# A change to a kernel

A Trainium2 kernel in raw Bass. Each change is traced through the code before it is run; then its result is given, and at the end why.

## The inputs

From the reference program:

~~~python
kernel_name = 'mk_seq_preln_d1_jaxref_r4_f6ece6'
~~~

The reference program's inputs, by name, type and shape:

~~~text
L0_attn_x: float32 [2, 2048, 256]
L0_attn_W1q: float32 [256, 256]
L0_attn_b1q: float32 [256]
L0_attn_W2q: float32 [256, 256]
L0_attn_b2q: float32 [256]
L0_attn_W1k: float32 [256, 256]
L0_attn_b1k: float32 [256]
L0_attn_W2k: float32 [256, 256]
L0_attn_b2k: float32 [256]
L0_attn_W1v: float32 [256, 256]
L0_attn_b1v: float32 [256]
L0_attn_W2v: float32 [256, 256]
L0_attn_b2v: float32 [256]
L0_attn_ln_w: float32 [256]
L0_attn_ln_b: float32 [256]
L0_ffn_tile_sigs: float32 [8, 32]
L0_ffn_W: float32 [8, 256, 256]
L0_ffn_b: float32 [8, 256]
~~~

## The kernel

This version passes the check below. Parts that the changes do not touch are left out, as marked.

~~~python
from contextlib import ExitStack
import concourse.bass as bass
from concourse import mybir
F32 = mybir.dt.float32
F32R = mybir.dt.float32r
I32 = mybir.dt.int32
ALU = mybir.AluOpType
ACT = mybir.ActivationFunctionType
AX_X = mybir.AxisListType.X
P = 128
NB = 2
T = 2048
C = 256
KC = C // P
GT = 512
CH = GT // P
PER = T // GT
STEPS = NB * PER
LAST = STEPS - 1
NT = 8
DP = 32
LOW = 32
EPS = 1e-5
# ... lines 24 to 34 stand in the diff
SPLITS = PER * CH - 1
ROUTED = 25
def mk_seq_kernel(nc, x, w1, w2, bias_cols, rows3, sigs2, ffn_w, ffn_b, pe, out):
    sorted_rows = nc.dram_tensor("sorted_rows", [SLOTS * P, ROW], F32, kind="Internal").ap()
    slot_rows = sorted_rows.rearrange("(n p) d -> n p d", p=P)
    x_gbp = x.rearrange("b (g c p) d -> b g p c d", p=P, c=CH)
    out_rows = out.rearrange("b s d -> (b s) d")
    with ExitStack() as ctx:
        def sb(name, shape, dt=F32):
            return ctx.enter_context(nc.sbuf_tensor(name, shape, dt))
        def ps(name):
            return ctx.enter_context(nc.psum_tensor(name, [P, 512], F32))
        def sem(name):
            return ctx.enter_context(nc.semaphore(name))
        w_stage = sb("w_stage", [P, 6, KC, C])
        w_sp = sb("w_sp", [P, 6, 2, KC, C], F32R)
        wf = sb("wf", [P, NT, 2, KC * C], F32R)
        b_cols = sb("b_cols", [P, 5, KC])
        b1c = b_cols[:, 0:3]
        b2c = b_cols[:, 3:5]
        row_stage = sb("row_stage", [P, 3, C])
        lnw_row, lnb_row, b2v_row = [row_stage[:, i] for i in range(3)]
        warm = sb("warm", [P, 1])
        ident = sb("ident", [P, P])
        tril = sb("tril", [P, P])
        half = sb("half", [P, CH])
        xt = [sb(f"xt{i}", [P, CH, C]) for i in range(2)]
        xres = [sb(f"xres{i}", [P, CH, ROW]) for i in range(2)]
# ... lines 63 to 70 left out
        k32 = sb("k32", [P, KC, GT])
        v32 = sb("v32", [P, CH, C])
        sc32 = sb("sc32", [P, GT])
        xnT = sb("xnT", [P, 2, KC, GT], F32R)
        qT = sb("qT", [P, 2, KC, GT], F32R)
        kT = sb("kT", [P, 2, KC, GT], F32R)
# ... lines 77 to 79 left out
        state = sb("state", [P, 2, KC * C], F32R)
        cen = sb("cen", [P, CH, C])
        st2 = sb("st2", [P, CH, 6])
        mv2 = sb("mv2", [P, CH, 2])
        ve2 = sb("ve2", [P, CH])
        rs2 = sb("rs2", [P, CH])
        st3 = sb("st3", [P, CH, 6])
        mv3 = sb("mv3", [P, CH, 2])
        ve3 = sb("ve3", [P, CH])
        nm3 = sb("nm3", [P, CH])
# ... lines 90 to 93 left out
        w_ps = ps("w_ps")
# ... lines 95 to 125 left out
        k_hi = sem("k_hi")
        k_lo = sem("k_lo")
# ... lines 128 to 143 left out
        var2 = sem("var2")
        rstd2 = sem("rstd2")
        x1_made = sem("x1_made")
        stat3 = sem("stat3")
        aggr3 = sem("aggr3")
        var3 = sem("var3")
        rstd3 = sem("rstd3")
        shift3 = sem("shift3")
        row_out = [sem(f"row_out{i}") for i in range(2)]
        sgn = sb("sgn", [2 * DP, 2, NT])
        sgn_r = sb("sgn_r", [2 * DP, NT], F32R)
        sig_in = sb("sig_in", [2 * DP, NT])
        bias_raw = [sb(f"bias_raw{i}", [LOW + 1, C]) for i in range(2)]
        bias_hl = sb("bias_hl", [P, NT * C], F32R)
        ones_r = sb("ones_r", [P, P], F32R)
        blank = sb("blank", [P, ROW])
# ... lines 160 to 162 left out
        def carve(*dims):
# ... lines 164 to 167 left out
            assert carved[0] <= 4 * KC * C
# ... lines 169 to 171 left out
        rsc = carve(NT, NJ)
        req = carve(NT, NJ)
        rcand = carve(NT, NJ)
        onehot = carve(NT, NJ)
        ranks = carve(2, NT, NJ)
        incl = carve(NT, NJ)
        before = carve(NT, NJ)
        place = carve(NT, NJ)
        slot_t = carve(NT, NJ)
        blk_gt = carve(NT, NJ)
        past = carve(NSLOT, NT)
# ... lines 183 to 187 left out
        revt = sb("revt", [P, NT, NJ])
        keep = sb("keep", [P, NT, NJ])
        blk_edge = sb("blk_edge", [P, NT, NJ])
        slot_no = sb("slot_no", [P, NSLOT, NT])
        keep8 = sb("keep8", [P, NT])
        sums8 = sb("sums8", [P, 3, NT])
        nblk, ends, starts = [sums8[:, i] for i in range(3)]
        tile_f = sb("tile_f", [P, NSLOT])
        tile_i = sb("tile_i", [1, NSLOT], I32)
# ... lines 197 to 202 left out
        H_ROWS = 6 * GT // ROW
        T_ROWS = 12 * GT // ROW
        ALL_ROWS = H_ROWS + T_ROWS
        REUSED = SLOTS - ALL_ROWS
        in_hT = sb("slot_rows", [P, T_ROWS, ROW])
        def row_buf(n):
            i = n % ALL_ROWS
            if i < H_ROWS:
                return in_h32[:, i * ROW:i * ROW + ROW]
# ... lines 212 to 218 left out
        def y_bank(n):
            return [ring[2], w_ps][n % 2] if n < NSLOT else [o_ps[0], ring[2], o_ps[1], w_ps][n % 4]
# ... lines 221 to 226 left out
        rv = sem("rv")
        rp = sem("rp")
        wf_t = sem("wf_t")
        wf_hi = sem("wf_hi")
        wf_lo = sem("wf_lo")
# ... lines 232 to 240 left out
        y_ps = sem("y_ps")
# ... lines 242 to 247 left out
        def cols(c):
            return slice(c * P, (c + 1) * P)
# ... lines 250 to 256 left out
        def _(sp):
# ... lines 258 to 278 left out
            for s in range(LAST):
# ... lines 280 to 283 left out
                if s + 2 < NT:
# ... lines 285 to 295 left out
            sp.wait_ge(fill, FILLS * LAST + 14)
            for n in range(H_ROWS, NSLOT):
# ... lines 298 to 300 left out
            for n in range(NSLOT, SLOTS):
# ... lines 302 to 305 left out
        def _(te):
            def mm3(o, lhs, rhs, start=True, stop=True, check=False):
                n = len(lhs)
                for k in range(n):
                    for i, (a, c) in enumerate(SPLIT):
                        last = te.matmul(o, lhs[k][a], rhs[k][c], start=start and k == 0 and i == 0,
                                         stop=stop and k == n - 1 and i == 2, skip_group_check=check)
                return last
            def wpair(m, k, n0, n1):
                return [w_sp[:, m, a, k, n0:n1] for a in range(2)]
            def front_transposes(s, first):
                te.wait_ge(xn_done, s + 1)
                for k in range(KC):
                    if not first:
                        te.wait_ge(v_sum if k else ktok_lo, 2 * s)
# ... lines 321 to 328 stand in the diff
                        te.wait_ge(w_lo, m // 2 + 1)
                    for k in range(KC):
                        if m == 0:
                            te.wait_ge(xnT_lo, 2 * s + 1 + k)
                        last = mm3(ring[(2 + m) % 3][:, :], [wpair(m // 2, k, m % 2 * P, m % 2 * P + P)],
                                   [[xnT[:, a, k, :] for a in range(2)]], start=k == 0, stop=k == KC - 1)
                    last.then_inc(fill, 1)
            def front_qk(s, which, first):
# ... lines 337 to 340 left out
                for j in (2 * which, 2 * which + 1):
# ... lines 342 to 345 left out
                    mm3(ring[(8 + j) % 3][:, :], [wpair(3 + which, k, j % 2 * P, j % 2 * P + P) for k in range(KC)],
                        [[hT[:, 2 * which + k, a, :] for a in range(2)] for k in range(KC)]).then_inc(fill, 1)
            def front_v(s, first):
# ... lines 349 to 352 left out
                for j in range(2):
# ... lines 354 to 357 left out
                    for c in (2 * j, 2 * j + 1):
                        last = mm3(ring[j][:, c % 2 * C:c % 2 * C + C],
                                   [[hT[:, 4 + k, a, cols(c)] for a in range(2)] for k in range(KC)],
                                   [wpair(5, k, 0, C) for k in range(KC)])
                    last.then_inc(fill, 1)
            def front_scores(s):
                te.wait_ge(q_lo, 2 * s + 2)
                te.wait_ge(k_lo, 2 * s + 2)
                if s:
                    te.wait_ge(sc_mask, s)
                for c in range(CH):
                    last = mm3(sc_ps[:, cols(c)], [[kT[:, a, k, cols(c)] for a in range(2)] for k in range(KC)],
                               [[qT[:, a, k, cols(c)] for a in range(2)] for k in range(KC)])
                last.then_inc(scores, 1)
            def front_ktok(s):
                for n in range(2):
# ... lines 374 to 377 left out
                    for i in range(4):
                        last = te.transpose(ring[(14 + n) % 3][:, cols(i)], k32[:, i % 2, cols(2 * n + i // 2)],
                                            ident[:, :])
                    last.then_inc(fill, 1)
            def back_chunk(s, c):
                i = CH * s + c
                if i >= 2:
                    te.wait_ge(o_cen, i - 1)
                o = o_ps[c % 2][:, 0:C]
                seen = has_state(s, c)
                if seen:
                    te.wait_ge(s_lo, splits_before(s, c))
                    mm3(o, [[qT[:, a, k, cols(c)] for a in range(2)] for k in range(KC)],
                        [[state[:, a, k * C:k * C + C] for a in range(2)] for k in range(KC)], stop=False)
                if c == 0:
                    te.wait_ge(v_lo, 2 * s + 2)
                    te.wait_ge(ktok_lo, 2 * s + 2)
                vs = [vtok[:, a, c, :] for a in range(2)]
                if not seen:
                    te.wait_ge(zeroed, s // PER + 1)
                if state_kept(s, c):
                    for k in range(KC):
                        last = mm3(s_ps[:, k * C:k * C + C], [[ktok[:, a, c, cols(k)] for a in range(2)]], [vs],
                                   start=False, check=True)
                    last.then_inc(s_ready, 1)
                if c == 0:
                    te.wait_ge(sc_lo, s + 1)
                mm3(o, [[scT[:, a, cols(c)] for a in range(2)]], [vs], start=not seen).then_inc(o_ready, 1)
            def tile_weights(t):
                te.wait_ge(tile_in[t % 2], 16 * (t // 2) + 16)
                if t:
                    te.wait_ge(wf_lo, t)
                for k in range(KC):
                    for o in range(KC):
                        last = te.transpose(w_ps[:, k * C + o * P:k * C + o * P + P],
                                            tile_stage[t % 2][:, o, cols(k)], ident[:, :])
                last.then_inc(wf_t, 1)
            def route_scores():
                te.wait_ge(rv, 3)
                te.wait_ge(table_in, 16)
                for j in range(NJ):
                    last = te.matmul(sc_ps[:, j * NT:j * NT + NT], peT[:, cols(j)], sgn_r[:, :],
                                     start=True, stop=True)
                last.then_inc(rp, 1)
            def route_counts():
                te.wait_ge(rv, 9)
# ... lines 424 to 438 left out
            te.wait_ge(rv, 10)
            front_scores(0)
            for s in range(LAST):
                front_transposes(s + 1, False)
                back_chunk(s, 0)
# ... lines 444 to 459 stand in the diff
                if n >= 3:
                    te.wait_ge(xb_lo, n - 2)
                elif n == 0:
                    te.wait_ge(ktok_lo, 2 * STEPS)
                elif n == 1:
                    te.wait_ge(v_sum, 2 * STEPS)
                else:
                    te.wait_ge(sc_mask, STEPS)
                for k in range(KC):
# ... lines 469 to 475 stand in the diff
                    te.wait_ge(y_done, y_before(n) + 1)
                te.matmul(y, ones_r[:, :], bias_hl[:, bass.ds(t * C, C)], start=True, stop=False)
                mm3(y, [[xb_all[:, n % XB, a, cols(k)] for a in range(2)] for k in range(KC)],
                    [[wf[:, bass.ds(t, 1), a, k * C:k * C + C].rearrange("p t c -> p (t c)") for a in range(2)]
                     for k in range(KC)], start=False).then_inc(y_ps, 1)
            def slots(ns):
                for n in ns:
                    if n + 2 < SLOTS:
                        slot_transposes(n + 2)
# ... lines 485 to 500 stand in the diff
            act.dma_start(b_cols[:, :, :].rearrange("p a k -> p (a k)"), bias_cols).then_inc(small_in, 16)
            act.dma_start(row_stage[:, :, :], rows3.partition_broadcast(P)).then_inc(small_in, 16)
            act.wait_ge(consts, 3)
            nc.scalar.activation(warm[:, :], half[:, 0:1], ACT.Gelu)
            def xnT_rounded(s):
                for k in range(KC):
                    act.wait_ge(fill, FILLS * s + 1 + k)
                    nc.scalar.copy(xnT[:, 0, k, :], ring[k][:, :]).then_inc(xnT_hi, 1)
            def hidden(s, m):
# ... lines 510 to 513 left out
                nc.scalar.copy(hT[:, m, 0, :], h32[:, m, :]).then_inc(h_hi, 1)
# ... lines 515 to 520 left out
            def k_rounded(s):
                for j in range(2):
                    act.wait_ge(fill, FILLS * s + 11 + j)
                    nc.scalar.activation(k32[:, j, :], ring[(10 + j) % 3][:, :], ACT.Identity,
                                         bias=b2c[:, K, j:j + 1]).then_inc(k_full, 1)
                    act.wait_ge(k_full, 2 * s + 1 + j)
                    nc.scalar.copy(kT[:, 0, j, :], k32[:, j, :]).then_inc(k_hi, 1)
            def v_rounded(s):
                for j in range(2):
                    act.wait_ge(v_sum, 2 * s + 1 + j)
                    nc.scalar.copy(vtok[:, 0, 2 * j:2 * j + 2, :], v32[:, 2 * j:2 * j + 2, :]).then_inc(v_hi, 1)
            def scores_rounded(s):
                act.wait_ge(sc_mask, s + 1)
                nc.scalar.copy(scT[:, 0, :], sc32[:, :]).then_inc(sc_hi, 1)
            def ktok_rounded(s):
                for n in range(2):
                    act.wait_ge(fill, FILLS * s + 15 + n)
                    nc.scalar.copy(ktok[:, 0, 2 * n:2 * n + 2, :],
                                   ring[(14 + n) % 3][:, :].rearrange("p (c d) -> p c d", c=2)
                                   ).then_inc(ktok_hi, 1)
            def state_rounded(s, c):
                if state_kept(s, c):
                    act.wait_ge(s_ready, splits_before(s, c) + 1)
                    nc.scalar.copy(state[:, 0, :], s_ps[:, :]).then_inc(s_hi, 1)
            def lead_norm(s, cs):
                if cs[0] == 0:
                    act.wait_ge(shift1, s + 1)
                    act.wait_ge(fill, FILLS * (s - 1) + 2)
                for c in cs:
                    last = nc.scalar.activation(xn[:, c, :], xt[s % 2][:, c, :], ACT.Identity, bias=sh1[:, c:c + 1],
                                                scale=rs1[:, c:c + 1])
                if cs[-1] == CH - 1:
                    last.then_inc(xn_done, 1)
            def tile_rounded(t):
                act.wait_ge(wf_t, t + 1)
                nc.scalar.copy(wf[:, t, 0, :], w_ps[:, :]).then_inc(wf_hi, 1)
                act.wait_ge(bias_set, 1)
                act.wait_ge(bias_in[t % 2], 16 * (t // 2) + 16)
                nc.scalar.copy(bias_hl[0:LOW + 1, t * C:t * C + C], bias_raw[t % 2][:, :]).then_inc(bias_hi, 1)
            for i in range(6):
                if i < 3:
                    act.wait_ge(w_in[i], 16)
                else:
                    act.wait_ge(w_scaled, 1)
                    act.wait_ge(w_in[i], 16)
                nc.scalar.copy(w_sp[:, i, 0, :, :], w_stage[:, i, :, :]).then_inc(w_hi, 1)
# ... lines 567 to 573 left out
            act.dma_start(sorted_rows.rearrange("(n p) d -> p n d", p=P),
                          blank[:, :].unsqueeze(1).broadcast_to([P, SLOTS, ROW])).then_inc(blank_in, 16)
# ... lines 576 to 580 left out
            def slot_norm(n):
# ... lines 582 to 584 left out
                else:
                    act.wait_ge(fill, FILLS * LAST + 2)
                r = row_buf(n)
                nc.scalar.activation(xn[:, n % CH, :], r[:, 0:C], ACT.Identity, bias=r[:, SHIFT:SHIFT + 1],
                                     scale=r[:, RSTD:RSTD + 1]).then_inc(xnb_done, 1)
            def slot_rounded(n):
                act.wait_ge(xb_t, n + 1)
                if n == 0:
                    act.wait_ge(fill, FILLS * LAST + 8)
                nc.scalar.copy(xb_all[:, n % XB, 0, :], t_bank(n)[:, 0:C]).then_inc(xb_hi, 1)
            for s in range(LAST):
                xnT_rounded(s + 1)
                state_rounded(s, 0)
                hidden(s + 1, 0)
                hidden(s + 1, 1)
                state_rounded(s, 1)
# ... lines 601 to 611 stand in the diff
                q_rounded(s + 1)
                k_rounded(s + 1)
# ... lines 614 to 620 stand in the diff
            def slots(ns):
                for n in ns:
                    if n + 3 < SLOTS:
                        slot_norm(n + 3)
                    if n + 2 < SLOTS:
                        slot_rounded(n + 2)
# ... lines 627 to 638 stand in the diff
                dve.wait_ge(x_in[s % 2], 16 * (s // 2 + 1))
                for c in range(CH):
                    nc.vector.bn_stats(st1[:, c, :], xt[s % 2][:, c, :]).then_inc(stat1, 1)
            def lead_var(s):
                dve.wait_ge(stat1, CH * s + CH)
                alone(dve, gate_dve)
                for c in range(CH):
                    last = nc.vector.bn_aggr(mv1[:, c, :], st1[:, c, :])
                last.then_inc(aggr1, 1)
# ... lines 648 to 650 left out
                nc.vector.tensor_scalar(nm1[:, :], mv1[:, :, 0], -1.0, None, ALU.mult)
                nc.vector.tensor_scalar(ve1[:, :], mv1[:, :, 1], EPS, None, ALU.add).then_inc(var1, 1)
            def lead_norm(s):
# ... lines 654 to 656 left out
                for c in range(CH):
                    last = nc.vector.tensor_scalar(xn[:, c, :], xt[s % 2][:, c, :], mv1[:, c, 0:1], rs1[:, c:c + 1],
                                                   ALU.subtract, ALU.mult)
                last.then_inc(xn_done, 1)
            def xnT_rest(s):
                for k in range(KC):
                    dve.wait_ge(xnT_hi, 2 * s + 1 + k)
                    nc.vector.tensor_tensor(xnT[:, 1, k, :], ring[k][:, :], xnT[:, 0, k, :].bitcast(F32),
                                            ALU.subtract).then_inc(xnT_lo, 1)
            def h_rest(s, m):
                dve.wait_ge(h_hi, 6 * s + m + 1)
                nc.vector.tensor_tensor(hT[:, m, 1, :], h32[:, m, :], hT[:, m, 0, :].bitcast(F32),
                                        ALU.subtract).then_inc(h_lo_dve, 1)
            def q_rest(s):
                for j in range(2):
                    dve.wait_ge(q_hi, 2 * s + 1 + j)
# ... lines 673 to 683 stand in the diff
                    nc.vector.tensor_tensor(ktok[:, 1, 2 * n:2 * n + 2, :],
                                            ring[(14 + n) % 3][:, :].rearrange("p (c d) -> p c d", c=2),
                                            ktok[:, 0, 2 * n:2 * n + 2, :].bitcast(F32),
                                            ALU.subtract).then_inc(ktok_lo, 1)
            def v_biased(s, j):
                dve.wait_ge(fill, FILLS * s + 13 + j)
                nc.vector.tensor_tensor(v32[:, 2 * j:2 * j + 2, :], ring[j][:, :].rearrange("p (c d) -> p c d", c=2),
                                        b2v_row[:, :].unsqueeze(1).broadcast_to([P, 2, C]),
                                        ALU.add).then_inc(v_sum, 1)
            def scores_masked(s):
                dve.wait_ge(scores, s + 1)
                nc.vector.tensor_tensor(sc32[:, :].rearrange("p (c i) -> p c i", c=CH),
                                        sc_ps[:, :].rearrange("p (c i) -> p c i", c=CH),
                                        tril[:, :].unsqueeze(1).broadcast_to([P, CH, P]), ALU.mult).then_inc(sc_mask, 1)
            def scores_rest(s):
                dve.wait_ge(sc_hi, s + 1)
                nc.vector.tensor_tensor(scT[:, 1, :], sc32[:, :], scT[:, 0, :].bitcast(F32),
                                        ALU.subtract).then_inc(sc_lo, 1)
            def state_cleared():
                nc.vector.memset(s_ps[:, :], 0.0).then_inc(zeroed, 1)
            def state_rest(s, c):
                if state_kept(s, c):
                    dve.wait_ge(s_hi, splits_before(s, c) + 1)
                    nc.vector.tensor_tensor(state[:, 1, :], s_ps[:, :], state[:, 0, :].bitcast(F32),
                                            ALU.subtract).then_inc(s_lo, 1)
                    if s == PER - 1 and c == CH - 2:
                        dve.wait_ge(s_lo, SPLITS)
                        state_cleared()
            def out_centred(s, c):
                i = CH * s + c
                o = o_ps[c % 2][:, 0:C]
                dve.wait_ge(o_ready, i + 1)
                nc.vector.bn_stats(st2[:, c, :], o).then_inc(o_stat, 1)
                dve.wait_ge(o_stat, i + 1)
                alone(dve, gate_dve)
                nc.vector.bn_aggr(mv2[:, c, :], st2[:, c, :]).then_inc(o_aggr, 1)
# ... lines 720 to 750 stand in the diff
                                        ALU.subtract).then_inc(wf_lo, 1)
                dve.wait_ge(bias_hi, t + 1)
                nc.vector.tensor_tensor(bias_hl[LOW:LOW + 1, t * C:t * C + C], bias_raw[t % 2][LOW:LOW + 1, :],
                                        bias_hl[LOW:LOW + 1, t * C:t * C + C].bitcast(F32),
                                        ALU.subtract).then_inc(bias_lo, 1)
            done = [0]
            def link(ins):
                done[0] += 1
                ins.then_inc(rv, 1)
                dve.wait_ge(rv, done[0])
            def over_t(a):
                return a.unsqueeze(1).broadcast_to([P, NT, NJ])
            def over_j(a):
                return a.unsqueeze(2).broadcast_to([P, NT, NJ])
            def by_j(a):
                return a.rearrange("p t j -> p j t")
            def route_signs():
# ... lines 768 to 770 left out
                link(nc.vector.tensor_tensor(sgn_r[:, :], sgn[:, 0, :], sgn[:, 1, :], ALU.subtract))
            def route_argmax():
                dve.wait_ge(rp, 1)
                dve.wait_ge(rconst, 7)
                link(nc.vector.tensor_copy(rsc[:, :, :], sc_ps[:, 0:NJ * NT].rearrange("p (j t) -> p t j", t=NT)))
                link(nc.vector.tensor_reduce(rmax[:, :], by_j(rsc[:, :, :]), AX_X, ALU.max))
                link(nc.vector.tensor_tensor(req[:, :, :], rsc[:, :, :], over_t(rmax[:, :]), ALU.is_ge))
                link(nc.vector.tensor_tensor(rcand[:, :, :], req[:, :, :], revt[:, :, :], ALU.mult))
# ... lines 779 to 783 left out
            def route_blocks():
                link(nc.vector.tensor_tensor_scan(incl[:, :, :].rearrange("p t j -> p (t j)"),
                                                  keep[:, :, :].rearrange("p t j -> p (t j)"),
                                                  ranks[:, 1].rearrange("p t j -> p (t j)"), 0.0,
                                                  ALU.mult, ALU.add))
                link(nc.vector.tensor_tensor(blk_gt[:, :, :], over_j(incl[:, :, NJ - 1]), blk_edge[:, :, :],
                                             ALU.is_gt))
                link(nc.vector.tensor_reduce(nblk, blk_gt[:, :, :], AX_X, ALU.add))
                link(nc.vector.tensor_tensor_scan(ends, keep8[:, :], nblk, 0.0, ALU.mult, ALU.add))
                link(nc.vector.tensor_tensor(starts, ends, nblk, ALU.subtract))
            def route_slots():
                link(nc.vector.tensor_tensor(before[:, :, :], incl[:, :, :], ranks[:, 1], ALU.subtract))
                link(nc.vector.tensor_tensor(before[:, :, :], before[:, :, :], ranks[:, 0], ALU.add))
                link(nc.vector.scalar_tensor_tensor(out=place[:, :, :], in0=over_j(starts), scalar=float(P),
                                                    in1=before[:, :, :], op0=ALU.mult, op1=ALU.add))
                link(nc.vector.tensor_tensor(slot_t[:, :, :], place[:, :, :], onehot[:, :, :], ALU.mult))
                link(nc.vector.tensor_reduce(slot[:, :], by_j(slot_t[:, :, :]), AX_X, ALU.add))
            def route_tables():
                link(nc.vector.tensor_copy(slot_i[:, 0], slot[:, :]))
                link(nc.vector.tensor_scalar(slot_i[:, 1], slot[:, :], float(NSLOT * P), None, ALU.add))
                link(nc.vector.tensor_tensor(past[:, :, :], slot_no[:, :, :],
                                             ends.unsqueeze(1).broadcast_to([P, NSLOT, NT]), ALU.is_ge))
                link(nc.vector.tensor_reduce(tile_f[:, :], past[:, :, :], AX_X, ALU.add))
                link(nc.vector.tensor_scalar(tile_i[:, :], tile_f[0:1, :], float(NT - 1), None, ALU.min))
# ... lines 808 to 812 left out
            def weights_rest(ws):
                for i in ws:
                    dve.wait_ge(w_hi, i + 1)
                    nc.vector.tensor_tensor(w_sp[:, i, 1, :, :], w_stage[:, i, :, :],
                                            w_sp[:, i, 0, :, :].bitcast(F32), ALU.subtract).then_inc(w_lo, 1)
# ... lines 818 to 821 left out
            nc.vector.tensor_scalar(w_stage[:, 3, :, :], w_stage[:, 3, :, :], INV_SCALE, None,
                                    ALU.mult).then_inc(w_scaled, 1)
            weights_rest((3, 4, 5))
            dve.wait_ge(small_in, 32)
            nc.vector.tensor_scalar(b2c[:, Q, :], b2c[:, Q, :], INV_SCALE, None, ALU.mult).then_inc(w_scaled, 1)
            lead_stat(1)
            lead_var(1)
            h_rest(0, 0)
            route_argmax()
            for m in (2, 4):
                h_rest(0, m)
            route_ranks()
# ... lines 834 to 840 stand in the diff
            dve.wait_ge(consts, 4)
            scores_masked(0)
            scores_rest(0)
            xnT_rest(1)
            state_rest(0, 0)
            out_centred(0, 0)
            def slot_rest(n):
                dve.wait_ge(xb_hi, n + 1)
                nc.vector.tensor_tensor(xb_all[:, n % XB, 1, :], t_bank(n)[:, 0:C],
                                        xb_all[:, n % XB, 0, :].bitcast(F32), ALU.subtract).then_inc(xb_lo, 1)
            def slot_out(n):
                dve.wait_ge(y_ps, n + 1)
                r = row_buf(n)[:, 0:C]
                nc.vector.tensor_tensor(r, y_bank(n)[:, 0:C], r, ALU.add).then_inc(y_done, 1)
            def slots(ns):
                for n in ns:
                    if n + 2 < SLOTS:
                        slot_rest(n + 2)
                    slot_out(n)
            for s in range(LAST):
                state_rest(s, 1)
                out_centred(s, 1)
                if s == 0:
                    route_blocks()
                if s + 2 < STEPS:
                    lead_stat(s + 2)
                    lead_var(s + 2)
# ... lines 868 to 924 stand in the diff
            nc.gpsimd.memset(ident[:, :], 0.0).then_inc(consts, 1)
            pool.wait_ge(consts, 1)
            nc.gpsimd.affine_select(out=ident[:, :], in_=ident[:, :], compare_op=ALU.not_equal, fill=1.0, base=0,
                                    pattern=[[-1, P]], channel_multiplier=1).then_inc(consts, 1)
            nc.gpsimd.memset(half[:, :], -0.5).then_inc(consts, 1)
            nc.gpsimd.memset(tril[:, :], 1.0).then_inc(rconst, 1)
            pool.wait_ge(rconst, 1)
            exact = dict(allow_small_or_imprecise_dtypes=True)
            def rstd_lead(s):
                pool.wait_ge(var1, s + 1)
                nc.gpsimd.tensor_tensor(rs1[:, :], ve1[:, :], half[:, :], ALU.pow).then_inc(rstd1, 1)
                pool.wait_ge(rstd1, s + 1)
                nc.gpsimd.tensor_tensor(sh1[:, :], nm1[:, :], rs1[:, :], ALU.mult).then_inc(shift1, 1)
            def residual(s):
# ... lines 939 to 941 left out
                nc.gpsimd.iota(xres[s % 2][:, :, PLACE].bitcast(I32), [[P, CH]], base=s * GT, channel_multiplier=1)
                nc.gpsimd.tensor_tensor(xres[s % 2][:, :, 0:C], xt[s % 2][:, :, :],
                                        lnb_row[:, :].unsqueeze(1).broadcast_to([P, CH, C]),
                                        ALU.add).then_inc(res_done, 1)
            def h_rest(s, m):
                pool.wait_ge(h_hi, 6 * s + m + 1)
                nc.gpsimd.tensor_tensor(hT[:, m, 1, :], h32[:, m, :], hT[:, m, 0, :].bitcast(F32),
                                        ALU.subtract).then_inc(h_lo_pool, 1)
            def v_rest(s):
                for j in range(2):
                    pool.wait_ge(v_hi, 2 * s + 1 + j)
# ... lines 953 to 970 stand in the diff
                                            in_=xres[s % 2][:, c, :], in_offset=None).then_inc(row_out[s % 2], 16)
            pool.wait_ge(consts, 3)
            rstd_lead(0)
            nc.gpsimd.affine_select(out=tril[:, :], in_=tril[:, :], compare_op=ALU.is_ge, fill=0.0, base=0,
                                    pattern=[[1, P]], channel_multiplier=-1).then_inc(consts, 1)
# ... lines 976 to 981 left out
                                    pattern=[[1, P]], channel_multiplier=-1).then_inc(rconst, 1)
            nc.gpsimd.iota(revt[:, :, :], [[-1, NT], [0, NJ]], base=NT, channel_multiplier=0, **exact)
            nc.gpsimd.iota(blk_edge[:, :, :], [[0, NT], [P, NJ]], base=0, channel_multiplier=0, **exact
                           ).then_inc(rconst, 1)
            nc.gpsimd.iota(slot_no[:, :, :], [[1, NSLOT], [0, NT]], base=0, channel_multiplier=0, **exact
# ... lines 987 to 992 stand in the diff
            rstd_lead(1)
            for m in (1, 3, 5):
                h_rest(0, m)
            v_rest(0)
            nc.gpsimd.memset(bias_hl[:, :].bitcast(F32), 0.0).then_inc(bias_set, 1)
# ... lines 998 to 1003 left out
            for s in range(LAST):
                if s == 1:
                    pool.wait_ge(blank_in, 16)
                    pool.wait_ge(rv, ROUTED)
                if s:
                    rstd_x1(s - 1)
                    rows_sorted(s - 1, (0, 1))
# ... lines 1011 to 1013 left out
                if s:
                    rows_sorted(s - 1, (2, 3))
                h_rest(s + 1, 3)
                h_rest(s + 1, 5)
                rstd_out(s)
                residual(s + 1)
                v_rest(s + 1)
            def slots(ns):
                for n in ns:
                    pool.wait_ge(y_done, n + 1)
                    pool.indirect_dma_start(out=out_rows,
                                            out_offset=bass.IndirectOffsetOnAxis(
# ... lines 1026 to 1044 stand in the diff
    import math
    import numpy as np
    pos = np.arange(seq, dtype=np.float32)[:, None]
    step = np.arange(0, dim, 2, dtype=np.float32) * np.float32(-math.log(10000.0) / dim)
    angle = (pos * np.exp(step.astype(np.float64)).astype(np.float32)).astype(np.float64)
    table = np.zeros((seq, dim), dtype=np.float32)
# ... lines 1051 to 1058 left out
def kernel(**inputs):
# ... lines 1060 to 1065 left out
    col = lambda name: x[name].reshape(KC, P).T
# ... lines 1067 to 1084 left out
~~~

## The check

Each version is built for the chip and then run in the instruction-level simulator with its race detector on. The run must end, and the outputs must be finite and agree with the reference within bounds. A version can fail by a data race, a semaphore race, a deadlock, NaN or inf, wrong values, a read of memory that it has not written, or a refusal by the build. The simulator fills memory that was never written with NaN and refuses most reads of bytes that still belong to an earlier tile. The race detector takes semaphore waits and drains, with what follows from them, as order. Queue order serves between TensorE's matmuls and transposes, except in the row-tile case below; on another engine it does not order a compute instruction's write after an earlier compute instruction's read, whatever the distance. It also counts as data races, when nothing orders them, two engines on one PSUM bank and 32-partition quadrant, reads included; two matmuls from different row tiles of one tiling mode into one bank and quadrant; and two Pool instructions in which different Q7 cores both read or both write the same 16 partitions, the cores being counted from each operand's start partition. A wait on an engine's compute instruction covers its earlier compute instructions. Most reads of SBUF or PSUM bytes last written under another tensor's name are refused, padding included.

## Change 1, to the kernel above

~~~diff
--- before.py
+++ after.py
@@ -24,11 +24,12 @@
 INV_SCALE = float((C * 512) ** -0.5)
 NJ = T // P
 SHIFT, RSTD, PLACE = C, C + 1, C + 2
-ROW = C + 3
+ROW = C + 4
 NSLOT = NJ + NT - 1
 SLOTS = NB * NSLOT
 NOWHERE = 2 * NB * T
 FILLS = 16
+KEPT = 23
 WARM = 24
 SPLIT = ((0, 0), (0, 1), (1, 0))
 Q, K, V = range(3)
@@ -321,8 +322,17 @@
                     for c in range(CH):
                         last = te.transpose(ring[k][:, cols(c)], xn[:, c, cols(k)], ident[:, :])
                     last.then_inc(fill, 1)
+            tiles = []
+            def tile_number():
+                n = len(tiles)
+                if n < KEPT:
+                    if n == 0:
+                        te.wait_ge(rv, ROUTED)
+                    tiles.append(te.value_load(tile_i[0:1, n:n + 1], min_val=0, max_val=NT - 1))
             def front_h(s, ms, first):
                 for m in ms:
+                    if 3 <= s < 7:
+                        tile_number()
                     if m >= 3:
                         te.wait_ge(gelu, 6 * s + m - 2)
                     if first and m % 2 == 0:
@@ -444,16 +454,16 @@
                 front_h(s + 1, (0, 1), False)
                 back_chunk(s, 1)
                 front_h(s + 1, (2, 3), False)
-                tile_weights(s)
+                tile_weights(s + 1 if s else 0)
                 back_chunk(s, 2)
                 front_h(s + 1, (4, 5), False)
+                if s == 0:
+                    tile_weights(1)
                 back_chunk(s, 3)
                 front_qk(s + 1, 0, False)
                 front_qk(s + 1, 1, False)
                 front_v(s + 1, False)
                 front_ktok(s + 1)
-                if s + 1 == LAST:
-                    tile_weights(NT - 1)
                 front_scores(s + 1)
             def slot_transposes(n):
                 te.wait_ge(xnb_done, n + 1)
@@ -469,7 +479,10 @@
                     last = te.transpose(t_bank(n)[:, cols(k)], xn[:, n % CH, cols(k)], ident[:, :])
                 last.then_inc(xb_t, 1)
             def slot_products(n):
-                t = te.value_load(tile_i[0:1, n % NSLOT:n % NSLOT + 1], min_val=0, max_val=NT - 1)
+                if n % NSLOT < KEPT:
+                    t = tiles[n % NSLOT]
+                else:
+                    t = te.value_load(tile_i[0:1, n % NSLOT:n % NSLOT + 1], min_val=0, max_val=NT - 1)
                 y = y_bank(n)[:, 0:C]
                 te.wait_ge(xb_lo, n + 1)
                 if y_before(n) is not None:
@@ -485,16 +498,15 @@
                     slot_products(n)
             slot_transposes(0)
             slot_transposes(1)
-            back_chunk(LAST, 0)
-            te.wait_ge(rv, ROUTED)
             te.wait_ge(wf_lo, NT)
             te.wait_ge(bias_lo, NT)
-            for c in range(1, CH):
-                slots((2 * c - 2, 2 * c - 1))
+            for c in range(CH):
+                slots((2 * c, 2 * c + 1))
                 back_chunk(LAST, c)
-            slots(range(2 * CH - 2, NSLOT))
+            slots(range(2 * CH, NSLOT))
             te.wait_ge(o_cen, CH * STEPS)
-            slots(range(NSLOT, SLOTS))
+            with te.Fori(0, 1) as _:
+                slots(range(NSLOT, SLOTS))
         @block.scalar
         def _(act):
             act.dma_start(sig_in[:, :], sigs2).then_inc(sigs_in, 16)
@@ -601,11 +613,13 @@
                 hidden(s + 1, 2)
                 hidden(s + 1, 3)
                 state_rounded(s, 2)
-                tile_rounded(s)
+                tile_rounded(s + 1 if s else 0)
                 if s + 2 < STEPS:
                     lead_norm(s + 2, (0, 1))
                 hidden(s + 1, 4)
                 hidden(s + 1, 5)
+                if s == 0:
+                    tile_rounded(1)
                 if s + 2 < STEPS:
                     lead_norm(s + 2, (2, 3))
                 state_rounded(s, 3)
@@ -614,7 +628,6 @@
                 v_rounded(s + 1)
                 ktok_rounded(s + 1)
                 if s + 1 == LAST:
-                    tile_rounded(NT - 1)
                     slot_norm(0)
                     slot_norm(1)
                 scores_rounded(s + 1)
@@ -627,12 +640,10 @@
             slot_norm(2)
             slot_rounded(0)
             slot_rounded(1)
-            state_rounded(LAST, 0)
-            slots((0, 1))
-            state_rounded(LAST, 1)
-            slots((2, 3))
-            state_rounded(LAST, 2)
-            slots(range(4, SLOTS))
+            for c in range(CH):
+                slots((2 * c, 2 * c + 1))
+                state_rounded(LAST, c)
+            slots(range(2 * CH, SLOTS))
         @block.vector
         def _(dve):
             def lead_stat(s):
@@ -673,11 +684,10 @@
                     nc.vector.scalar_tensor_tensor(out=qT[:, 1, j, :], in0=ring[(8 + j) % 3][:, :],
                                                    scalar=b2c[:, Q, j:j + 1], in1=qT[:, 0, j, :].bitcast(F32),
                                                    op0=ALU.add, op1=ALU.subtract).then_inc(q_lo, 1)
-            def k_rest(s):
-                for j in range(2):
-                    dve.wait_ge(k_hi, 2 * s + 1 + j)
-                    nc.vector.tensor_tensor(kT[:, 1, j, :], k32[:, j, :], kT[:, 0, j, :].bitcast(F32),
-                                            ALU.subtract).then_inc(k_lo, 1)
+            def k_rest(s, j):
+                dve.wait_ge(k_hi, 2 * s + 1 + j)
+                nc.vector.tensor_tensor(kT[:, 1, j, :], k32[:, j, :], kT[:, 0, j, :].bitcast(F32),
+                                        ALU.subtract).then_inc(k_lo, 1)
             def ktok_rest(s):
                 for n in range(2):
                     dve.wait_ge(ktok_hi, 2 * s + 1 + n)
@@ -720,31 +730,31 @@
                 dve.wait_ge(o_aggr, i + 1)
                 nc.vector.scalar_tensor_tensor(out=cen[:, c, :], in0=o, scalar=mv2[:, c, 0:1], in1=lnw_row[:, :],
                                                op0=ALU.subtract, op1=ALU.mult).then_inc(o_cen, 1)
-            def out_var(cs=slice(0, CH)):
-                nc.vector.tensor_scalar(ve2[:, cs], mv2[:, cs, 1], EPS, None, ALU.add).then_inc(var2, 1)
-            def x1_final(s, cs, part=0):
-                if cs[0] == 0 or part:
-                    dve.wait_ge(rstd2, s + 1 + part)
+            def out_var():
+                nc.vector.tensor_scalar(ve2[:, :], mv2[:, :, 1], EPS, None, ALU.add).then_inc(var2, 1)
+            def x1_final(s, cs):
+                if cs[0] == 0:
+                    dve.wait_ge(rstd2, s + 1)
                     dve.wait_ge(res_done, s + 1)
                 for c in cs:
                     nc.vector.scalar_tensor_tensor(out=xres[s % 2][:, c, 0:C], in0=cen[:, c, :],
                                                    scalar=rs2[:, c:c + 1], in1=xres[s % 2][:, c, 0:C],
                                                    op0=ALU.mult, op1=ALU.add).then_inc(x1_made, 1)
-            def x1_stats(s, cs=range(CH)):
+            def x1_stats(s, cs):
                 dve.wait_ge(x1_made, CH * s + cs[-1] + 1)
                 for c in cs:
                     last = nc.vector.bn_stats(st3[:, c, :], xres[s % 2][:, c, 0:C])
-                last.then_inc(stat3, 1)
-            def x1_var(s, cs=range(CH), part=0):
-                dve.wait_ge(stat3, s + 1 + part)
+                if cs[-1] == CH - 1:
+                    last.then_inc(stat3, 1)
+            def x1_var(s):
+                dve.wait_ge(stat3, s + 1)
                 alone(dve, gate_dve)
-                for c in cs:
+                for c in range(CH):
                     last = nc.vector.bn_aggr(mv3[:, c, :], st3[:, c, :])
                 last.then_inc(aggr3, 1)
-                dve.wait_ge(aggr3, s + 1 + part)
-                cs = slice(cs[0], cs[-1] + 1)
-                nc.vector.tensor_scalar(nm3[:, cs], mv3[:, cs, 0], -1.0, None, ALU.mult)
-                nc.vector.tensor_scalar(ve3[:, cs], mv3[:, cs, 1], EPS, None, ALU.add).then_inc(var3, 1)
+                dve.wait_ge(aggr3, s + 1)
+                nc.vector.tensor_scalar(nm3[:, :], mv3[:, :, 0], -1.0, None, ALU.mult)
+                nc.vector.tensor_scalar(ve3[:, :], mv3[:, :, 1], EPS, None, ALU.add).then_inc(var3, 1)
             def tile_rest(t):
                 dve.wait_ge(wf_hi, t + 1)
                 nc.vector.tensor_tensor(wf[:, t, 1, :], w_ps[:, :], wf[:, t, 0, :].bitcast(F32),
@@ -834,7 +844,8 @@
             dve.wait_ge(w_scaled, 2)
             q_rest(0)
             lead_norm(1)
-            k_rest(0)
+            k_rest(0, 0)
+            k_rest(0, 1)
             v_biased(0, 0)
             v_biased(0, 1)
             ktok_rest(0)
@@ -868,57 +879,56 @@
                 h_rest(s + 1, 0)
                 state_rest(s, 2)
                 out_centred(s, 2)
-                tile_rest(s)
+                tile_rest(s + 1 if s else 0)
                 if s == 0:
                     route_slots()
                 h_rest(s + 1, 2)
                 out_centred(s, 3)
                 out_var()
+                if s == 0:
+                    tile_rest(1)
                 h_rest(s + 1, 4)
                 q_rest(s + 1)
                 state_rest(s, 3)
                 x1_final(s, (0, 1))
-                k_rest(s + 1)
+                k_rest(s + 1, 0)
+                x1_final(s, (2,))
+                k_rest(s + 1, 1)
                 v_biased(s + 1, 0)
                 v_biased(s + 1, 1)
+                x1_final(s, (3,))
                 if s == 0:
                     route_tables()
+                x1_stats(s, (0, 1))
                 ktok_rest(s + 1)
                 if s + 1 == LAST:
-                    tile_rest(NT - 1)
+                    slot_rest(0)
                 scores_masked(s + 1)
-                x1_final(s, (2,))
+                x1_stats(s, (2, 3))
                 scores_rest(s + 1)
                 if s + 1 == LAST:
-                    slot_rest(0)
                     slot_rest(1)
+                    x1_var(s)
                 else:
                     xnT_rest(s + 2)
-                state_rest(s + 1, 0)
-                out_centred(s + 1, 0)
-                x1_final(s, (3,))
-                x1_stats(s)
-                x1_var(s)
-            part = (range(CH - 1), (CH - 1,))
-            slots((0, 1))
-            state_rest(LAST, 1)
-            out_centred(LAST, 1)
-            slots((2, 3))
-            state_rest(LAST, 2)
-            out_centred(LAST, 2)
-            out_var(slice(0, CH - 1))
-            slots((4,))
-            x1_final(LAST, part[0])
-            x1_stats(LAST, part[0])
-            x1_var(LAST, part[0])
-            slots((5,))
-            out_centred(LAST, CH - 1)
-            out_var(slice(CH - 1, CH))
-            slots((6,))
-            x1_final(LAST, part[1], 1)
-            x1_stats(LAST, part[1])
-            x1_var(LAST, part[1], 1)
-            slots(range(7, SLOTS))
+                    state_rest(s + 1, 0)
+                    out_centred(s + 1, 0)
+                    x1_var(s)
+            for c in range(CH):
+                slots((2 * c, 2 * c + 1))
+                state_rest(LAST, c)
+                out_centred(LAST, c)
+            out_var()
+            slots((8, 9))
+            x1_final(LAST, (0, 1))
+            slots((10,))
+            x1_final(LAST, (2, 3))
+            slots((11,))
+            x1_stats(LAST, (0, 1))
+            slots((12,))
+            x1_stats(LAST, (2, 3))
+            x1_var(LAST)
+            slots(range(13, SLOTS))
         @block.gpsimd
         def _(pool):
             pool.dma_start(peT, pe).then_inc(table_in, 16)
@@ -953,18 +963,17 @@
                     nc.gpsimd.tensor_tensor(vtok[:, 1, 2 * j:2 * j + 2, :], v32[:, 2 * j:2 * j + 2, :],
                                             vtok[:, 0, 2 * j:2 * j + 2, :].bitcast(F32),
                                             ALU.subtract).then_inc(v_lo, 1)
-            def rstd_out(s, cs=slice(0, CH), part=0):
-                pool.wait_ge(var2, s + 1 + part)
-                nc.gpsimd.tensor_tensor(rs2[:, cs], ve2[:, cs], half[:, cs], ALU.pow).then_inc(rstd2, 1)
-            def rstd_x1(s, cs=slice(0, CH), part=0):
-                pool.wait_ge(var3, s + 1 + part)
-                nc.gpsimd.tensor_tensor(xres[s % 2][:, cs, RSTD], ve3[:, cs], half[:, cs], ALU.pow
-                                        ).then_inc(rstd3, 1)
-                pool.wait_ge(rstd3, s + 1 + part)
-                nc.gpsimd.tensor_tensor(xres[s % 2][:, cs, SHIFT], nm3[:, cs], xres[s % 2][:, cs, RSTD], ALU.mult
+            def rstd_out(s):
+                pool.wait_ge(var2, s + 1)
+                nc.gpsimd.tensor_tensor(rs2[:, :], ve2[:, :], half[:, :], ALU.pow).then_inc(rstd2, 1)
+            def rstd_x1(s):
+                pool.wait_ge(var3, s + 1)
+                nc.gpsimd.tensor_tensor(xres[s % 2][:, :, RSTD], ve3[:, :], half[:, :], ALU.pow).then_inc(rstd3, 1)
+                pool.wait_ge(rstd3, s + 1)
+                nc.gpsimd.tensor_tensor(xres[s % 2][:, :, SHIFT], nm3[:, :], xres[s % 2][:, :, RSTD], ALU.mult
                                         ).then_inc(shift3, 1)
-            def rows_sorted(s, cs, part=0):
-                pool.wait_ge(shift3, s + 1 + part)
+            def rows_sorted(s, cs):
+                pool.wait_ge(shift3, s + 1)
                 for c in cs:
                     at = slot_i[:, s // PER, CH * (s % PER) + c:CH * (s % PER) + c + 1]
                     pool.indirect_dma_start(out=sorted_rows, out_offset=bass.IndirectOffsetOnAxis(ap=at, axis=0),
@@ -987,6 +996,8 @@
                            ).then_inc(rconst, 1)
             pool.wait_ge(small_in, 32)
             residual(0)
+            for i in range(2):
+                nc.gpsimd.memset(xres[i][:, :, PLACE:ROW], 0.0)
             nc.gpsimd.memset(blank[:, :], 0.0).then_inc(blank_set, 1)
             pool.wait_ge(blank_set, 1)
             nc.gpsimd.memset(blank[:, PLACE:PLACE + 1].bitcast(I32), NOWHERE).then_inc(blank_set, 1)
@@ -1026,19 +1037,14 @@
                                                 ap=row_buf(n)[:, PLACE:PLACE + 1].bitcast(I32), axis=0),
                                             in_=row_buf(n)[:, 0:C], in_offset=None,
                                             bounds_check=NB * T - 1, oob_is_err=False).then_inc(sent[n >= REUSED], 16)
-            part = (slice(0, CH - 1), slice(CH - 1, CH))
             rstd_x1(LAST - 1)
             rows_sorted(LAST - 1, range(CH))
-            slots((0, 1))
-            rstd_out(LAST, part[0])
-            slots((2, 3))
-            rstd_x1(LAST, part[0])
-            rows_sorted(LAST, range(CH - 1))
-            rstd_out(LAST, part[1], 1)
-            slots((4, 5))
-            rstd_x1(LAST, part[1], 1)
-            rows_sorted(LAST, (CH - 1,), 1)
-            slots(range(6, SLOTS))
+            slots(range(6))
+            rstd_out(LAST)
+            slots((6, 7))
+            rstd_x1(LAST)
+            rows_sorted(LAST, range(CH))
+            slots(range(8, SLOTS))
             pool.wait_ge(sent[0], 16 * REUSED)
             pool.wait_ge(sent[1], 16 * (SLOTS - REUSED))
 def position_table(seq, dim):
~~~

### Trace

1. Hunks in order.
- Constants: ROW 259 to 260; KEPT = 23.
- TensorE: `tile_number` loads `tile_i` into registers inside `front_h`. Tile weights are moved one step earlier. `slot_products` takes kept values. The tail reorders `back_chunk(LAST, c)` against slots, and the last slots sit in `te.Fori(0, 1)`.
- ScalarE: `tile_rounded` moves to match (wf, w_ps, wf_hi). `tile_rounded(NT - 1)` goes, and the tail loops slots before `state_rounded`.
- VectorE: `k_rest(s, j)` is split; partial `out_var`, `x1_*` are made whole (var2, stat3, aggr3, var3). The step loop is reordered, with `slot_rest(0)` ahead of `scores_masked(s + 1)`. The tail is reordered.
- Pool: the `part` arguments go; a memset of `xres[i][:, :, PLACE:ROW]` comes after `residual(0)`. The tail is reordered.

2. ROW = 260. H_ROWS = 3072 // 260 = 11 and T_ROWS = 6144 // 260 = 23, the same as with 259 (11 and 23). REUSED is 46 - 34 = 12 either way. Growth is one word per row: `slot_rows` 23 words, `xres` 4 + 4, `blank` 1, under 130 bytes per partition. The total cannot be formed from the printed lines, and growth is small.

3. Kept tile numbers. NSLOT = 16 + 8 - 1 = 23 = KEPT, so `n % NSLOT < KEPT` always holds. `front_h` runs with s = 3, 4, 5, 6, six values of m each: 24 calls, of which 23 load. The first does `te.wait_ge(rv, ROUTED)`; rv reaches 25 through `route_tables` in VectorE's iteration 0, while TensorE asks in its own iteration s = 2. Up to `route_tables`, VectorE's iteration 0 needs nothing from TensorE beyond `front_ktok(1)` and its neighbours, which come earlier. The wait removed from the tail is therefore replaced. Whether 23 live registers fit is not shown; the Trainium skill does not say.

4. Tile weights. TensorE: s = 0 does tiles 0 and 1; s = 1 does 2; s = 6 does 7. ScalarE and VectorE use the same indices, so all eight are made in order. At s = 0 TensorE's `tile_weights(1)` waits `wf_lo` 1, given by `tile_rest(0)` after `out_centred(0, 2)`; that needs `back_chunk(0, 2)`, issued before. VectorE's `tile_rest(1)` stands after `out_centred(0, 3)`, which needs `back_chunk(0, 3)`; TensorE issues that after `tile_weights(1)`, which does not wait for `tile_rest(1)`. ScalarE reaches `tile_rounded(1)` after `hidden(1, 5)`, fed by `front_h(1, (4, 5))`, issued before. No cycle appears there. The loads of `tile_stage` on the SP queue are among lines left out.

5. The `Fori(0, 1)` body runs once; its waits are on counts that rise to fixed values. The registers in `tiles` are loaded before it. Nothing printed shows a fault there.

6. VectorE's step loop, last trip s = 6, s + 1 = LAST = 7. The new order is `ktok_rest(7)`, then
`if s + 1 == LAST:` / `slot_rest(0)`, then `scores_masked(s + 1)`. The question is whether `slot_rest(0)` can get its input before the scores are masked.
- `slot_rest(0)` begins `dve.wait_ge(xb_hi, n + 1)`, so xb_hi >= 1.
- The printed increment of xb_hi is in ScalarE's `slot_rounded`: `nc.scalar.copy(xb_all[:, n % XB, 0, :], ...).then_inc(xb_hi, 1)`.
- The first call of `slot_rounded` is after the ScalarE step loop: `slot_norm(2)`, `slot_rounded(0)`.

7. What ScalarE does before that in its trip s = 6: `v_rounded(7)`, `ktok_rounded(7)`, `slot_norm(0)`, `slot_norm(1)`, `scores_rounded(s + 1)`. The last begins `act.wait_ge(sc_mask, s + 1)` with argument 7, so sc_mask >= 8. Increments of sc_mask come from `scores_masked`, one per call: calls 0 to 6 give 7, and `scores_masked(7)` gives the eighth. That call stands on VectorE behind `slot_rest(0)`.

So VectorE waits for xb_hi 1, which ScalarE gives only after `scores_rounded(7)`; ScalarE waits for sc_mask 8, which VectorE gives only after `slot_rest(0)`. Each queue is in order: the Trainium skill's PSUM page calls the ScalarE and VectorE queues strict FIFO, so neither can go past its wait.

8. Is there an escape in an unseen line? The ScalarE range is complete: hunk lines 614 to 620 end with `scores_rounded(s + 1)`, lines 621 to 626 hold `def slots`, and the next hunk starts with `slot_norm(2)`, `slot_rounded(0)`. On VectorE the hunk shows the neighbouring lines whole. Raw queues are not reordered by a scheduler. In the old code `slot_rest(0)` came after `scores_masked(7)` and `scores_rest(7)`, so ScalarE could leave its loop first. The cycle is closed on every schedule.

9. The new Pool memset. `residual(0)` writes `iota(xres[0][:, :, PLACE].bitcast(I32), ..., base=0)`; afterwards
`for i in range(2):` / `nc.gpsimd.memset(xres[i][:, :, PLACE:ROW], 0.0)` writes columns 258 and 259, and PLACE = 258. For i = 0 it lays zero over the row numbers just made. No wait stands between the two writes. The next printed `iota` into xres[0] is `residual(2)`, after the rows of step 0 are to be sorted. Step 0's 512 rows would all carry destination 0, so output rows 1 to 511 would not be stored from them. For i = 1, `residual(1)` comes later, after a Pool wait on blank_set that covers the memset, and rewrites PLACE properly. This is a second real fault, but its wrong output would show only after the output stores. Whether the unordered pair of Pool writes counts as a race is not settled: the check names a write after an earlier read, and both start at partition 0, so the same cores write the same partitions.

10. Remaining places. In the tail, TensorE issues slots (0, 1) before `back_chunk(LAST, 0)`; ScalarE and VectorE follow with the same pairs, 2c and 2c + 1. VectorE's `out_var()` gives var2 = 8, which Pool's `rstd_out(LAST)` asks for; Pool's `slots(range(6))` needs y_done 6, already given. `x1_final(LAST, ...)` needs rstd2 8 after slots (8, 9), and Pool supplies it before its slots (6, 7). `x1_stats` increments stat3 once per step, matching `x1_var`'s s + 1. None of these is reached past step 7's cycle.

11. Weighing. The cycle of xb_hi against sc_mask is certain, and it comes before the tail stores. The zeroed PLACE words would spoil the result only if the run ended; a race report on the two Pool writes is possible but not certain. The forecast is that the run stops with VectorE at `slot_rest(0)` and ScalarE at `scores_rounded(7)`.

Verdict before the run: it deadlocks (chance of passing: 2 in 100).

### Result

The version failed with a data race.

~~~text
RaceCondition: Single-core race (core 0)
WRITE(xres0) without proper synchronization with prior op WRITE(xres0) which is Pool instruction #22, but this WRITE is only synchronized with Pool instructions through #16.
Prior Instruction I-5488 :  PL Iota wait:S[x_in0]>=16 out=[dt.int32@xres0_set+258:[[1040, 128], [260, 4]]] pattern=[[128, 4]] base=0 channel_multiplier=1 
Current Instruction I-5490 :  PL Memset out=[dt.float32@xres0_set+258:[[1040, 128], [260, 4], [1, 2]]] mode=Const constant=0 
~~~

## Trying a fix

Step 9 names it: the Iota, I-5488, is Pool instruction #22; the Memset, I-5490, is synchronized only through #16, and both write at xres0+258. Only padding column 259 needs zero, since `iota` owns PLACE. Steps 6 and 7's certain deadlock is mended too.

~~~diff
--- before.py
+++ after.py
@@ -902,10 +902,9 @@
                 x1_stats(s, (0, 1))
                 ktok_rest(s + 1)
-                if s + 1 == LAST:
-                    slot_rest(0)
                 scores_masked(s + 1)
                 x1_stats(s, (2, 3))
                 scores_rest(s + 1)
                 if s + 1 == LAST:
+                    slot_rest(0)
                     slot_rest(1)
                     x1_var(s)
@@ -998,5 +997,5 @@
             residual(0)
             for i in range(2):
-                nc.gpsimd.memset(xres[i][:, :, PLACE:ROW], 0.0)
+                nc.gpsimd.memset(xres[i][:, :, PLACE + 1:ROW], 0.0)
             nc.gpsimd.memset(blank[:, :], 0.0).then_inc(blank_set, 1)
             pool.wait_ge(blank_set, 1)
~~~

The memset now writes column 259 alone, which no `iota` touches, and the wait on `blank_set` covers it before any row is sent. `scores_masked(7)` no longer waits for `xb_hi`, so `scores_rounded(7)` and then `slot_rounded(0)` can follow. No semaphore count and no space total changes. The reordered tail and the left-out SP loads have not run yet, so a further hidden fault is the main risk; a pass is likelier. Chance of passing: 77 in 100.

The patched version passed the check.

The run bears out the cause: with the memset confined to column 259, no race is reported and the check passes; the patched version was not run on a chip. The patch cures the fault, adds no wait and keeps the padding. It gives up the early `slot_rest(0)`, now behind `scores_rest(s + 1)`. No run showed the deadlock or tested that hunk alone, so it rests on the printed order.

## Why change 1 failed

The check's rule decides: waits and drains give order, and among compute instructions queue order serves only between TensorE's matmuls and transposes, except in the row-tile case, so two Pool compute writes to shared bytes with no wait or drain between them race. Before the change `iota` had no such memset behind it. A chip would be harmed too: by the GPSIMD page a core starts the next instruction after its share of the last, so zeros follow the row numbers, and step 0's 512 rows would carry destination 0 (not run).

The trace in hindsight. Step 9 found the exact pair and the missing wait, then left it open: "Whether the unordered pair of Pool writes counts as a race is not settled". It looked only at the write-after-read clause and the Q7-core clause. The check's sentence on waits, drains and queue order settles two Pool writes.

Step 11 ranked a cycle in the last trip, s = 6, above this pair. Both Pool writes come before Pool's step loop and run on every schedule, so the race is met first; "possible but not certain" was false.

The xb_hi against sc_mask cycle of steps 6 to 8 follows from the printed code, but the failing run did not reach it.

To carry over. When a memset is added to clear padding in a buffer that the same engine has already partly filled, compare its column range with each earlier write and read there, keep it off data still needed, and under this checker look for a wait or a drain between any overlapping pair outside TensorE. Of several faults, rank first the one that the run meets earliest.
